# A change to a kernel

A Trainium2 kernel in raw Bass. Each change is traced through the code before it is run; then its result is given, and at the end why.

## The inputs

From the reference program:

~~~python
kernel_name = 'mk_seq_postln_d2_jaxref_r4_ad9d0a'
~~~

The reference program's inputs, by name, type and shape:

~~~text
L0_attn_x: float32 [2, 2048, 256]
L0_attn_ln1_g: float32 [256]
L0_attn_ln1_b: float32 [256]
L0_attn_in_proj_w: float32 [256, 1024]
L0_attn_conv_w: float32 [512, 1, 4]
L0_attn_conv_b: float32 [512]
L0_attn_x_proj_w: float32 [512, 32]
L0_attn_dt_proj_w: float32 [16, 512]
L0_attn_dt_proj_b: float32 [512]
L0_attn_A_log: float32 [512, 16]
L0_attn_D_skip: float32 [512]
L0_attn_out_proj_w: float32 [512, 256]
L0_attn_ln2_g: float32 [256]
L0_attn_ln2_b: float32 [256]
L0_attn_q_w: float32 [256, 256]
L0_attn_k_w: float32 [256, 64]
L0_attn_v_w: float32 [256, 64]
L0_attn_o_w: float32 [256, 256]
L0_attn_ln3_g: float32 [256]
L0_attn_ln3_b: float32 [256]
L0_attn_w1: float32 [256, 1024]
L0_attn_w2: float32 [1024, 256]
L0_attn_w3: float32 [256, 1024]
L0_ffn_centroids: float32 [8, 256]
L0_ffn_ln_g: float32 [256]
L0_ffn_ln_b: float32 [256]
L0_ffn_w1: float32 [8, 256, 1024]
L0_ffn_b1: float32 [8, 1024]
L0_ffn_w2: float32 [8, 1024, 256]
L0_ffn_b2: float32 [8, 256]
L1_attn_alpha: float32 []
L1_attn_Wq: float32 [256, 256]
L1_attn_bq: float32 [256]
L1_attn_Wk: float32 [256, 256]
L1_attn_bk: float32 [256]
L1_attn_Wv: float32 [256, 256]
L1_attn_bv: float32 [256]
L1_attn_W_o: float32 [16, 16, 16]
L1_attn_Wfc: float32 [256, 256]
L1_attn_bfc: float32 [256]
L1_ffn_w1: float32 [256, 1024]
L1_ffn_b1: float32 [1024]
L1_ffn_w2: float32 [1024, 256]
L1_ffn_b2: float32 [256]
~~~

## The kernel

This version passes the check below. Parts that the changes do not touch are left out, as marked.

~~~python
from contextlib import ExitStack
import numpy as np
import concourse.bass as bass
from concourse import mybir
F32 = mybir.dt.float32
BF16 = mybir.dt.bfloat16
I32 = mybir.dt.int32
U32 = mybir.dt.uint32
ALU = mybir.AluOpType
ACT = mybir.ActivationFunctionType
AX = mybir.AxisListType
P = 128
B, L, D = 2, 2048, 256
T = B * L
NT = T // P
TPB = L // P
KD = D // P
CH = 512
TPC = CH // P
NC = T // CH
EPS = 1e-5
DI, DS, DC = 512, 16, 4
ND = DI // P
H, DH = 16, 16
# ... lines 25 to 29 left out
FF = 1024
NF = FF // P
E = 8
CAP = T // E
WA_COLS, WB_COLS = 6144, 8192
class Chain:
    def __init__(self, eng, sem):
        self.eng, self.sem, self.n = eng, sem, 0
    def restart(self):
        self.eng.sem_clear(self.sem)
        self.n = 0
    def post(self, ins):
        ins.then_inc(self.sem, 1)
        self.n += 1
    def join(self):
        self.eng.wait_ge(self.sem, self.n)
# ... lines 46 to 48 left out
class Core:
    def __init__(self, nc, ctx, args, out):
        self.nc, self.ctx, self.a, self.out = nc, ctx, args, out
        sb = self.sb(ctx)
        self.X = sb("X", [P, NT, D], F32)
        self.WA = sb("WA", [P, WA_COLS], F32)
        self.WB = sb("WB", [P, WB_COLS], F32)
        self.ident = sb("ident", [P, P], F32)
        self.identb = sb("identb", [P, P], BF16)
        self.stats = sb("stats", [P, NT, 6], F32)
        self.mean = sb("mean", [P, NT], F32)
        self.rstd = sb("rstd", [P, NT], F32)
        self.lnt = sb("lnt", [P, 3, NT], F32)
        self.slots = sb("slots", [P, NT], U32)
        self.sorted = nc.dram_tensor("sorted", (T, D), F32, kind="Internal").ap()
        self.hidden = nc.dram_tensor("hidden", (T, D), F32, kind="Internal").ap()
        self.PS = ctx.enter_context(nc.psum_tensor("PS", [P, 8, CH], F32))
        self.chain_v = nc.alloc_semaphore("chain_v")
        self.chain_a = nc.alloc_semaphore("chain_a")
        self.first_sem = self.chain_a.num + 1
        self.stage_sems = []
        self.pool_sems = 0
    def sb(self, ctx):
        return lambda name, shape, dt: ctx.enter_context(self.nc.sbuf_tensor(name, shape, dt))
    def sem(self, name):
        self.stage_sems.append(
            self.nc.alloc_semaphore(name, num=self.first_sem + len(self.stage_sems)))
        return self.stage_sems[-1]
    def pool_dma_sem(self, name):
# ... lines 78 to 83 stand in the diff
            self.nc.release_semaphore(s)
        self.stage_sems = []
    def sems(self, stage, names):
        return [self.sem(f"{stage}_{n}") for n in names.split()]
def each_tile(eng, body, n=NT):
    with eng.Fori(0, n // 4) as i:
        for j in range(4):
            body(4 * i + j)
def row_stats(dve, k, tile, rows=None):
    return dve.bn_stats(k.stats[:, tile, :], k.X[:, tile, :] if rows is None else rows)
def tiles_of(first, n):
    return slice(first, first + n) if isinstance(first, int) else bass.ds(first, n)
def variances(dve, k, chain, var_ready, first=0, n=NT):
# ... lines 97 to 105 left out
    dve.scalar_tensor_tensor(out=v, in0=d, scalar=0.25, in1=v, op0=ALU.mult,
                             op1=ALU.add).then_inc(var_ready, 1)
def inverse_roots(dve, k, chain, std_ready, turn, first=0, n=NT):
    dve.wait_ge(std_ready, turn)
    chain(dve.reciprocal(k.rstd[:, tiles_of(first, n)], k.lnt[:, 0, 0:n]))
def finish_norm_dve(dve, k, chain, var_ready, std_ready, turn=1, first=0, n=NT):
    variances(dve, k, chain, var_ready, first, n)
    inverse_roots(dve, k, chain, std_ready, turn, first, n)
def finish_norm_act(act, k, var_ready, std_ready, turn=1, n=NT):
    act.wait_ge(var_ready, turn)
    act.activation(k.lnt[:, 0, 0:n], k.lnt[:, 2, 0:n], ACT.Sqrt).then_inc(std_ready, 1)
def normalised(dve, k, out, tile, rows=None):
    rows = k.X[:, tile, :] if rows is None else rows
    one = tiles_of(tile, 1)
    return dve.tensor_scalar(out, rows, k.mean[:, one], k.rstd[:, one], ALU.subtract, ALU.mult)
def load_weight(eng, dst, src, sem):
    eng.dma_start(dst, src.rearrange("(c p) n -> p c n", p=P)).then_inc(sem, 16)
def load_columns(eng, dst, src, sem):
    eng.dma_start(dst, src.rearrange("(c p) -> p c", p=P), allow_slow_non_contiguous=True)\
        .then_inc(sem, 16)
HALF = 2
MB = ND // HALF
# ... lines 128 to 130 left out
def w_uses():
    order = []
    for c in range(-2, NC + 1):
        for kind, q, n in (("conv", c + 1, ND), ("out", c - 1, TPC // 2), ("bc", c + 1, 1),
                           ("turn", c + 2, KD), ("dt", c + 1, ND), ("xs", c + 2, ND),
                           ("gp", c + 2, ND)):
# ... lines 137 to 141 left out
def stage_mamba(k):
    nc, a, X, PS = k.nc, k.a, k.X, k.PS
    with ExitStack() as ctx:
        sb = k.sb(ctx)
# ... lines 146 to 153 left out
        gb = sb("m_gb", [P, 2, KD], F32)
# ... lines 155 to 161 left out
        sel = sb("m_sel", [96, DS, P], BF16)
# ... lines 163 to 168 left out
        hn = sb("m_hn", [P, TPC, D], F32)
        hT = sb("m_hT", [P, KD, CH], F32)
# ... lines 171 to 186 left out
        use = w_uses()
        def bank(kind, q, m=0):
            return PS[:, 5 + use[kind, q, m] % 3, :]
        def full(eng, kind, q, m=0):
            eng.wait_ge(w_full, use[kind, q, m] + 1)
        def freed(kind, q, m=0):
# ... lines 193 to 200 left out
        with nc.Block() as block:
            @block.sync
            def _(sp):
# ... lines 204 to 236 left out
            def _(pool):
                pool.memset(sel[:, :, :], 0.0).then_inc(sel_zero, 1)
                pool.wait_ge(sel_zero, 1)
                for part in range(3):
                    rows = sel[32 * part:32 * part + 32, :, :]
# ... lines 242 to 588 left out
QB = 4
# ... lines 590 to 597 left out
    scores = [[(i, CH * c, min(CH, P * (i + 1) - CH * c), P * i - CH * c, P * (c == J), 0)
               for i in range(QB * J, QB * J + QB) for c in range(J + 1)] for J in range(NJ)]
# ... lines 600 to 603 left out
    scores, turned = [], []
# ... lines 605 to 618 left out
        scores, turned = causal_windows() if causal else band_windows()
        per = 1 if causal else 2
        rate, lead, build_lead, step = (4.2, 5, 5, 0.5) if causal else (2.0, 6, 6, 0.7)
        told, multiplied, projected, gap = (3, 6, 7, 0.7) if causal else (4.5, 8.5, 10, 0.9)
# ... lines 623 to 628 left out
        acts = []
        for n, (q, _) in enumerate(self.windows):
# ... lines 631 to 633 left out
        at, when, ended, began, reached = float("inf"), [], {}, {}, {}
# ... lines 635 to 654 left out
        need = []
# ... lines 656 to 666 left out
        for b, c, begin in reversed(prepared):
# ... lines 668 to 670 left out
        for kind, way in (("rows", 1), ("out", 1), (None, -1)):
# ... lines 672 to 682 left out
        self.use, self.item, self.source, ready = {}, {}, [], {}
# ... lines 684 to 707 left out
        self.order = [a[1:] for a in sorted(acts, key=lambda a: a[0])]
        self.items = len(self.item)
def stage_attention(k, causal):
    nc, a, X, PS = k.nc, k.a, k.X, k.PS
    nk = KV // 2 if causal else NHP
    tag = "g" if causal else "w"
    plan = Plan(causal)
    order, wins, first, use = plan.order, plan.windows, plan.first, plan.use
    per = 1 if causal else 2
    KRING = 2 * NJ if causal else NJ
    slots = 3 if causal else 4
# ... lines 719 to 721 left out
    with ExitStack() as ctx:
        sb = k.sb(ctx)
        QT = k.WB[0:KM, :].bitcast(BF16).rearrange("p (u h n) -> p u h n", u=QRING, h=NHP)
        o_w = k.WA[:, 0:4 * D].rearrange("p (g n) -> p g n", g=4)
        at = 4 * D
# ... lines 727 to 769 left out
        hT = sb(tag + "_hT", [P, 2, KD, CH], F32)
# ... lines 771 to 781 left out
            return nc.dram_tensor(tag + name, shape, dt, kind="Internal").ap()
# ... lines 783 to 824 left out
        with nc.Block() as block:
# ... lines 826 to 1165 left out
            def _(dve):
# ... lines 1167 to 1189 left out
                for what, *x in order:
# ... lines 1191 to 1197 left out
                    elif what == "parts":
                        q, = x
                        J = block_of(q)[1]
# ... lines 1201 to 1421 left out
def stage_mlp(k, kind):
    nc, a, X, PS = k.nc, k.a, k.X, k.PS
    swiglu, expert, gelu = (kind == x for x in ("swiglu", "expert", "gelu"))
    tag = "f" if gelu else kind[0]
    with ExitStack() as ctx:
        sb = k.sb(ctx)
        def weights(arena, at, c):
            return arena[:, at:at + 2048].rearrange("p (c n) -> p c n", c=c)
# ... lines 1430 to 1445 left out
        hn = sb(tag + "_hn", [P, 2, TPC, D], F32)
        hT = sb(tag + "_hT", [P, 2, KD, CH], F32)
        G = sb(tag + "_G", [P, NF, CH], F32)
        sa = sb(tag + "_sa", [P, 2, CH], F32)
        io = sb(tag + "_io", [P, 2, TPC, D], F32)
# ... lines 1451 to 1454 left out
        w_e, rows_in = ([k.sem(f"{tag}_{n}{u}") for u in range(2)] for n in ("w_e", "rows"))
        stored = k.pool_dma_sem(tag + "_stored") if expert else k.sem(tag + "_stored")
        gathered = [k.pool_dma_sem(f"{tag}_gathered{u}") for u in range(NT // TPC)] \
# ... lines 1458 to 1467 left out
        with nc.Block() as block:
# ... lines 1469 to 1551 left out
            def _(act):
# ... lines 1553 to 1570 left out
                def body(c, it, u, first, last):
                    for f in range(NF):
# ... lines 1573 to 1577 left out
                        else:
                            at = NF * c + f if expert else f
                            act.activation(G[:, f, :], PS[:, f % 2, :],
                                           ACT.Gelu_apprx_tanh if expert else ACT.Gelu,
                                           bias=b1[:, bass.ds(at, 1)]).then_inc(G_ready, 1)
# ... lines 1583 to 1593 left out
            def _(dve):
# ... lines 1595 to 1603 left out
                def rows(c, u):
                    for j in range(TPC):
                        tile = TPC * c + j
                        if swiglu:
                            ins = normalised(dve, k, hn[:, u, j, :], tile)
                        else:
                            ins = dve.tensor_scalar(hn[:, u, j, :], X[:, tile, :], 1.0, None,
                                                    ALU.mult)
                        ins.then_inc(hn_ready, 1)
                def body(c, it, u, first, last):
# ... lines 1614 to 1622 left out
                    for j in range(TPC):
                        tile = TPC * c + j
                        src = PS[:, 6 + j % 2, 0:D]
                        dve.wait_ge(down, TPC * c + j + 9)
                        if swiglu:
                            dve.wait_ge(x_sum, TPC * c + j + 1)
                            ins = dve.tensor_tensor(X[:, tile, :], src, io[:, u, j, :], ALU.add)
                        elif expert:
                            dve.wait_ge(freed, c + 1)
                            ins = dve.tensor_copy(io[:, u, j, :], src)
                        else:
                            ins = dve.tensor_tensor(X[:, tile, :], src, X[:, tile, :], ALU.add)
# ... lines 1635 to 1681 left out
            def _(pe):
                pe.sem_inc(down, 8)
                if not swiglu:
                    pe.wait_ge(b_in, 16 * (4 if expert else 2))
                    pe.wait_ge(ones_set, 1)
# ... lines 1687 to 1689 left out
                if not expert:
                    pe.wait_ge(w_in, 16 * (3 if swiglu else 2))
                def transpose(c, it, u):
                    if expert:
                        pe.wait_ge(rows_in[u], 16 * it + 16)
                    else:
                        pe.wait_ge(hn_ready, TPC * c + TPC)
                    for kd in range(KD):
                        for j in range(TPC):
                            mm = pe.transpose(PS[:, 4 + kd, P * j:P * j + P],
                                              hn[:, u, j, P * kd:P * kd + P], k.ident[:, :])
                        mm.then_inc(hnT, 1)
                def body(c, it, u, first, last):
                    if expert:
                        pe.wait_ge(w_e[u], 32 * it + 32)
                    pe.wait_ge(hT_ready, KD * c + KD)
                    for f in range(NF):
                        pe.wait_ge(G_ready, NF * c + f + 1)
                        if swiglu:
                            pe.wait_ge(silu, NF * c + f + 1)
# ... lines 1710 to 1715 left out
                        mm.then_inc(up, 1)
                    if not last:
                        transpose(c + 1, it if u == 0 else it + 1, 1 - u)
                    pe.wait_ge(G_ready, NF * c + NF + 2)
                    for j in range(TPC):
                        pe.wait_ge(x_out, TPC * c + j + 7)
                        dst = PS[:, 6 + j % 2, 0:D]
                        for f in range(NF):
                            mm = pe.matmul(dst, G[:, f, P * j:P * j + P], w2[u][:, f, :],
                                           start=(f == 0), stop=(f == NF - 1 and swiglu))
                        if not swiglu:
                            mm = pe.matmul(dst, ones_row[:, :], b2[:, c if expert else 0, :],
                                           start=False, stop=True)
                        mm.then_inc(down, 1)
                transpose(0, 0, 0)
# ... lines 1731 to 1752 stand in the diff
        low = sb("r_low", [P, E, NT], F32)
        neg = sb("r_neg", [P, E, NT], F32)
        fold = sb("r_fold", [P, E, NT], F32)
# ... lines 1756 to 1765 stand in the diff
        pick = sb("r_pick", [P, NT], BF16)
        run = sb("r_run", [P, NT], F32)
        reach = sb("r_reach", [P, FAN, NT], BF16)
# ... lines 1769 to 1828 stand in the diff
                                      PS[:, 2, 0:E * NT].rearrange("p (t e) -> p e t", e=E)))
                raw = score[:, :, :].bitcast(U32)
                chain(dve.tensor_scalar(bits[every], raw, 16, None, ALU.logical_shift_right))
                chain(dve.tensor_copy(high[every], bits[every]))
                chain(dve.tensor_scalar(bits[every], raw, 0xFFFF, None, ALU.bitwise_and))
                chain.post(dve.tensor_copy(low[every], bits[every]))
                chain.post(dve.tensor_scalar(neg[every], high[every], 32768.0, None, ALU.is_ge))
# ... lines 1836 to 1838 left out
                chain(dve.tensor_tensor(fold[every], fold[every], neg[every], ALU.mult))
                chain(dve.scalar_tensor_tensor(out=high[every], in0=high[every], scalar=32769.0,
                                               in1=fold[every], op0=ALU.add, op1=ALU.add))
                chain(dve.tensor_scalar(fold[every], low[every], -2.0, 65535.0, ALU.mult, ALU.add))
                chain(dve.tensor_tensor(fold[every], fold[every], neg[every], ALU.mult))
                chain(dve.scalar_tensor_tensor(out=low[every], in0=low[every], scalar=1.0,
                                               in1=fold[every], op0=ALU.add, op1=ALU.add))
# ... lines 1846 to 1896 stand in the diff
                    search(key[:, :])
                    take_above(key[:, :])
                    chain(dve.tensor_scalar(tie[:, :], key[:, :], found, None, ALU.is_equal))
                    chain(dve.tensor_tensor(key[:, :], low[:, e, :], tie[:, :], ALU.mult))
                    search(key[:, :])
# ... lines 1902 to 1973 stand in the diff
        for stage in stages:
            stage(core)
            core.end_stage()
def constants():
    p, q = np.arange(P)[:, None], np.arange(P)[None, :]
    f32 = np.float32
    rotation = f32(1.0) / np.power(f32(10000.0), np.arange(0, DH, 2, dtype=f32) / f32(DH))
# ... lines 1981 to 2006 left out
def kernel(**inputs):
# ... lines 2008 to 2011 left out
    for name, value in {**inputs, **constants()}.items():
# ... lines 2013 to 2015 left out
        args[name] = nc.dram_tensor(f"in_{name}", v.shape, mybir.dt.from_np(v.dtype),
# ... lines 2017 to 2021 left out
~~~

## The check

Each version is built for the chip and then run in the instruction-level simulator with its race detector on. The run must end, and the outputs must be finite and agree with the reference within bounds. A version can fail by a data race, a semaphore race, a deadlock, NaN or inf, wrong values, a read of memory that it has not written, or a refusal by the build. The simulator fills memory that was never written with NaN and refuses most reads of bytes that still belong to an earlier tile. The race detector takes semaphore waits and drains, with what follows from them, as order. Queue order serves between TensorE's matmuls and transposes, except in the row-tile case below; on another engine it does not order a compute instruction's write after an earlier compute instruction's read, whatever the distance. It also counts as data races, when nothing orders them, two engines on one PSUM bank and 32-partition quadrant, reads included; two matmuls from different row tiles of one tiling mode into one bank and quadrant; and two Pool instructions in which different Q7 cores both read or both write the same 16 partitions, the cores being counted from each operand's start partition. A wait on an engine's compute instruction covers its earlier compute instructions. Most reads of SBUF or PSUM bytes last written under another tensor's name are refused, padding included.

## Change 1, to the kernel above

~~~diff
--- before.py
+++ after.py
@@ -78,6 +78,8 @@
         self.pool_sems += 1
         return self.nc.alloc_semaphore(name, num=256 - self.pool_sems)
     def end_stage(self):
+        if not self.stage_sems:
+            return
         end = self.first_sem + len(self.stage_sems)
         self.nc.all_engine_barrier(sems_to_clear=range(self.first_sem, end))
         for s in self.stage_sems:
@@ -1731,22 +1733,47 @@
                 chunks(pe, body)
 def stage_swiglu(k):
     stage_mlp(k, "swiglu")
-def stage_experts(k):
-    stage_mlp(k, "expert")
 def stage_final(k):
     stage_mlp(k, "gelu")
 FAN = 15
 STEPS = (4096, 256, 16, 1)
+ASKS = 2 * (len(STEPS) + 1) + 2
+ROWS, COLS = CAP // 32 + 1, 32
+class ExpertPlan:
+    def __init__(self):
+        acts = []
+        for e in range(E):
+            told = ASKS * (e + 1) if e < E - 1 else ASKS * (E - 1) + 1
+            begin, unit = ASKS * (e + 1) + 7.5, ASKS / 17
+            acts += [(told + 2.5, "ids", e), (told + 2.6, "copy", e), (begin, "turn", e)]
+            acts += [(begin + unit * (1 + f), "up", e, f) for f in range(NF)]
+            for j in range(TPC):
+                acts += [(begin + unit * (9 + 2 * j + h), "down", e, j, h) for h in range(2)]
+                acts.append((begin + unit * (10 + 2 * j) + 0.05, "out", e, j))
+        acts += [(g, "ask", g) for g in range(ASKS * (E - 1) + 1)]
+        self.order = [a[1:] for a in sorted(acts, key=lambda a: a[0])]
+        asks = [i for i, a in enumerate(self.order) if a[0] == "ask"]
+        self.between = [self.order[p + 1:q] for p, q in zip([-1] + asks, asks)]
+        self.after = self.order[asks[-1] + 1:]
 def stage_route(k):
     nc, a, X, PS = k.nc, k.a, k.X, k.PS
+    plan = ExpertPlan()
     with ExitStack() as ctx:
         sb = k.sb(ctx)
+        w1, w2 = ([k.WB[:, 4096 * u + at:4096 * u + at + 2048].rearrange("p (c n) -> p c n", c=c)
+                   for u in range(2)] for at, c in ((0, KD), (2048, NF)))
+        G = k.WA[:, 0:NF * CH].rearrange("p (f n) -> p f n", f=NF)
+        XN = sb("r_XN", [P, NT, D], F32)
+        hn = sb("r_hn", [P, 2, TPC, D], F32)
+        hT = sb("r_hT", [P, 2, KD, CH], F32)
+        io = sb("r_io", [P, 2, TPC, D], F32)
         gb = sb("r_gb", [P, 2, KD], F32)
+        b1r = sb("r_b1r", [E * NF, P], F32)
+        b1 = sb("r_b1", [P, E * NF], F32)
+        b2 = sb("r_b2", [P, E, D], F32)
         cent = sb("r_cent", [E, D], F32)
         centT = sb("r_centT", [P, KD, E], F32)
-        hn = sb("r_hn", [P, 2, D], F32)
-        hT = sb("r_hT", [P, 2, KD, P], F32)
-        XN = sb("r_XN", [P, NT, D], F32)
+        sT = sb("r_sT", [E, 2, CH], F32)
         score = sb("r_score", [P, E, NT], F32)
         bits = sb("r_bits", [P, E, NT], U32)
         high = sb("r_high", [P, E, NT], F32)
@@ -1756,10 +1783,9 @@
         grid = sb("r_grid", [P, len(STEPS), FAN], F32)
         before = sb("r_before", [P, P], F32)
         onesb = sb("r_onesb", [P, P], BF16)
+        onesf = sb("r_onesf", [P, P], F32)
         ones = sb("r_ones", [P, NT], F32)
         left = sb("r_left", [P, NT], F32)
-        slot = sb("r_slot", [P, NT], F32)
-        base = sb("r_base", [P, 1], F32)
         key = sb("r_key", [P, NT], F32)
         tie = sb("r_tie", [P, NT], F32)
         sel = sb("r_sel", [P, NT], F32)
@@ -1769,60 +1795,173 @@
         count = sb("r_count", [P, FAN], BF16)
         hit = sb("r_hit", [P, FAN], F32)
         one = sb("r_one", [P, 8], F32)
+        rank_bits = sb("r_rank_bits", [P, 2, NT], U32)
+        rank = sb("r_rank", [P, 2, NT], F32)
+        counting = sb("r_counting", [P, NT], F32)
+        tile_row = sb("r_tile_row", [P, NT], F32)
+        own_row = sb("r_own_row", [P, 1], F32)
+        hot = sb("r_hot", [P, NT, ROWS], BF16)
+        hot_own = sb("r_hot_own", [P, NT, ROWS], BF16)
+        hot_tile = sb("r_hot_tile", [P, NT, ROWS], BF16)
+        hot_col = sb("r_hot_col", [P, NT, COLS], BF16)
+        ids = sb("r_ids", [ROWS, 2, COLS], U32)
+        idx = sb("r_idx", [P, E, TPC], U32)
         need, found, n_hit, total = (one[:, i:i + 1] for i in range(4))
-        (w_in, var_ready, std_ready, c_T, hn_ready, hnT, hT_ready, sc_mm, asked, told,
-         summed, ranked, slots_ready) = k.sems(
-            "r", "w_in var std c_T hn_ready hnT hT_ready sc_mm asked told summed ranked slots")
-        scattered = k.pool_dma_sem("r_scattered")
-        ASKS = 2 * (len(STEPS) + 1) + 1
+        listed = nc.dram_tensor("r_listed", (E, ROWS * COLS), U32, kind="Internal").ap()
+        (w_in, b_in, var_ready, std_ready, small_T, small_out, counted, ones_set, xn, hnT, hT_ready, sc_mm,
+         sc_out, sc_T, asked, told, ranked, hot_done, ids_mm, ids_out, xn_st, up, G_ready, down,
+         x_out, combined, stat, x_norm) = k.sems(
+            "r", "w_in b_in var std small_T small_out counted ones_set xn hnT hT_ready sc_mm "
+            "sc_out sc_T asked told ranked hot ids_mm ids_out xn_st up G_ready down "
+            "x_out combined stat x_norm")
+        w_e, list_st, list_in = ([k.sem(f"r_{n}{u}") for u in range(2)]
+                                 for n in ("w_e", "list_st", "list_in"))
+        h_in = [k.sem(f"r_h_in{c}") for c in range(NC)]
+        gathered, scattered = ([k.pool_dma_sem(f"r_{n}{u}") for u in range(2)]
+                               for n in ("gathered", "scattered"))
+        N_IN = 16 * 8
         with nc.Block() as block:
             @block.sync
             def _(sp):
                 for i, name in enumerate(("L0_ffn_ln_g", "L0_ffn_ln_b")):
                     load_columns(sp, gb[:, i, :], a[name], w_in)
-                for dst, src in ((cent[:, :], "L0_ffn_centroids"), (grid[:, :, :], "c_grid"),
-                                 (before[:, :], "c_before")):
-                    sp.dma_start(dst, a[src]).then_inc(w_in, 16)
+                for dst, src in ((cent[:, :], a["L0_ffn_centroids"]),
+                                 (before[:, :], a["c_before"]),
+                                 (grid[:, :, :], a["c_grid"]),
+                                 (b1r[:, :], a["L0_ffn_b1"].rearrange("e (f p) -> (e f) p", p=P))):
+                    sp.dma_start(dst, src).then_inc(w_in, 16)
+                b2x = a["L0_ffn_b2"].rearrange("(one e) d -> one e d", one=1)
+                for half in range(2):
+                    es = slice(E // 2 * half, E // 2 * half + E // 2)
+                    sp.dma_start(b2[:, es, :], b2x[:, es, :].broadcast_to([P, E // 2, D]))\
+                        .then_inc(w_in, 16)
+                w1x = a["L0_ffn_w1"].rearrange("e (c p) n -> e p c n", p=P)
+                w2x = a["L0_ffn_w2"].rearrange("e (c p) n -> e p c n", p=P)
+                def weights(e):
+                    if e >= 2:
+                        sp.wait_ge(down, TPC * (e - 1))
+                    sp.dma_start(w1[e % 2], w1x[e]).then_inc(w_e[e % 2], 16)
+                    sp.dma_start(w2[e % 2], w2x[e]).then_inc(w_e[e % 2], 16)
+                rows = k.sorted.rearrange("(c j p) d -> c p j d", p=P, j=TPC)
+                for c in range(NC):
+                    sp.wait_ge(xn, TPC * c + TPC)
+                    sp.dma_start(rows[c], XN[:, TPC * c:TPC * c + TPC, :]).then_inc(xn_st, 16)
+                for e in range(2):
+                    weights(e)
+                for e in range(E):
+                    if e >= 2:
+                        weights(e)
+                    sp.wait_ge(ids_out, e + 1)
+                    sp.dma_start(listed[e].rearrange("(a b) -> a b", b=COLS), ids[:, e % 2, :])\
+                        .then_inc(list_st[e % 2], 16)
+                    sp.wait_ge(list_st[e % 2], 16 * (e // 2 + 1))
+                    sp.dma_start(idx[:, e, :],
+                                 listed[e, 1:1 + CAP].rearrange("(p c) -> p c", c=TPC))\
+                        .then_inc(list_in[e % 2], 16)
+                hidden = k.hidden.rearrange("(c j p) d -> c p j d", p=P, j=TPC)
+                for u in range(2):
+                    sp.wait_ge(scattered[u], 16 * TPC * E // 2)
+                for c in range(NC):
+                    sp.dma_start(XN[:, TPC * c:TPC * c + TPC, :], hidden[c]).then_inc(h_in[c], 16)
             @block.gpsimd
             def _(pool):
-                for t in range(NT):
-                    if t == 0:
-                        pool.wait_ge(slots_ready, 1)
-                    pool.indirect_dma_start(
-                        k.sorted, bass.IndirectOffsetOnAxis(ap=k.slots[:, t:t + 1], axis=0),
-                        XN[:, t, :], None).then_inc(scattered, 16)
-                pool.wait_ge(scattered, 16 * NT)
+                def one_hots(e):
+                    pool.wait_ge(ranked, 2 * e + 1)
+                    if e:
+                        pool.wait_ge(ids_mm, e)
+                    pool.tensor_tensor(hot_tile[:, :, :], hot[:, :, :],
+                                       tile_row[:, :].unsqueeze(2).broadcast_to([P, NT, ROWS]),
+                                       ALU.mult).then_inc(hot_done, 1)
+                    pool.tensor_tensor(hot_own[:, :, :], hot[:, :, :],
+                                       own_row[:, :].unsqueeze(2).broadcast_to([P, NT, ROWS]),
+                                       ALU.mult).then_inc(hot_done, 1)
+                def gather(e):
+                    pool.wait_ge(list_in[e % 2], 16 * (e // 2 + 1))
+                    if e >= 2:
+                        pool.wait_ge(hnT, KD * (NC + e - 1))
+                    for c in range(TPC):
+                        pool.indirect_dma_start(
+                            hn[:, e % 2, c, :], None, k.sorted,
+                            bass.IndirectOffsetOnAxis(ap=idx[:, e, c:c + 1], axis=0))\
+                            .then_inc(gathered[e % 2], 16)
+                def scatter(e):
+                    for c in range(TPC):
+                        pool.wait_ge(x_out, TPC * e + c + 1)
+                        pool.indirect_dma_start(
+                            k.hidden, bass.IndirectOffsetOnAxis(ap=idx[:, e, c:c + 1], axis=0),
+                            io[:, e % 2, c, :], None).then_inc(scattered[e % 2], 16)
+                pool.memset(onesf[:, :], 1.0).then_inc(ones_set, 1)
+                pool.wait_ge(xn_st, 16 * NC)
+                for e in range(E):
+                    if e == E - 1:
+                        one_hots(e)
+                        gather(e - 1)
+                    elif e:
+                        gather(e - 1)
+                    if e >= 3:
+                        scatter(e - 3)
+                    if e < E - 1:
+                        one_hots(e)
+                gather(E - 1)
+                for e in range(E - 3, E):
+                    scatter(e)
             @block.scalar
             def _(act):
-                act.sem_inc(hT_ready, 2)
                 finish_norm_act(act, k, var_ready, std_ready)
-                act.wait_ge(w_in, 16 * 5)
-                with act.Fori(0, NT // 2) as it:
-                    for u in range(2):
-                        t = 2 * it + u
-                        act.wait_ge(hnT, t + 3)
-                        act.wait_ge(sc_mm, t + 1)
+                act.wait_ge(w_in, N_IN)
+                for c in range(NC + 1):
+                    if c < NC:
                         for kd in range(KD):
-                            e = act.activation(hT[:, u, kd, :], PS[:, u, P * kd:P * kd + P],
-                                               ACT.Identity, scale=gb[:, 0, kd:kd + 1],
-                                               bias=gb[:, 1, kd:kd + 1])
-                        e.then_inc(hT_ready, 1)
+                            act.wait_ge(hnT, KD * c + kd + 1)
+                            if c >= 2:
+                                act.wait_ge(sc_mm, c - 1)
+                            act.activation(hT[:, c % 2, kd, :], PS[:, 4 + 2 * (c % 2) + kd, :],
+                                           ACT.Identity, scale=gb[:, 0, kd:kd + 1],
+                                           bias=gb[:, 1, kd:kd + 1]).then_inc(hT_ready, 1)
+                    if c:
+                        act.wait_ge(sc_mm, c)
+                        if c >= 3:
+                            act.wait_ge(sc_T, c - 2)
+                        act.activation(sT[:, (c - 1) % 2, :], PS[0:E, (c - 1) % 2, :], ACT.Copy)\
+                            .then_inc(sc_out, 1)
+                act.wait_ge(small_out, 2)
+                for e in range(E):
+                    for kd in range(KD):
+                        act.wait_ge(hnT, KD * (NC + e) + kd + 1)
+                        act.activation(hT[:, e % 2, kd, :], PS[:, 4 + kd, :], ACT.Identity,
+                                       scale=gb[:, 0, kd:kd + 1],
+                                       bias=gb[:, 1, kd:kd + 1]).then_inc(hT_ready, 1)
+                    for f in range(NF):
+                        act.wait_ge(up, NF * e + f + 1)
+                        act.activation(G[:, f, :], PS[:, f % 2, :], ACT.Gelu_apprx_tanh,
+                                       bias=b1[:, NF * e + f:NF * e + f + 1]).then_inc(G_ready, 1)
+                finish_norm_act(act, k, var_ready, std_ready, 2)
+                act.wait_ge(x_norm, 1)
+                for t in range(NT // 2, NT):
+                    act.activation(X[:, t, :], X[:, t, :], ACT.Identity, scale=k.rstd[:, t:t + 1],
+                                   bias=left[:, t:t + 1])
             @block.vector
             def _(dve):
                 chain = Chain(dve, k.chain_v)
                 chain.restart()
                 finish_norm_dve(dve, k, chain, var_ready, std_ready)
-                dve.wait_ge(w_in, 16 * 5)
-                dve.wait_ge(c_T, 1)
-                dve.tensor_copy(centT[:, :, :], PS[:, 6, 0:KD * E].rearrange("p (c e) -> p c e", c=KD))\
-                    .then_inc(c_T, 1)
-                with dve.Fori(0, NT // 2) as it:
-                    for u in range(2):
-                        t = 2 * it + u
-                        dve.wait_ge(hnT, t + 1)
-                        normalised(dve, k, hn[:, u, :], t).then_inc(hn_ready, 1)
-                        normalised(dve, k, XN[:, t, :], t)
-                dve.wait_ge(sc_mm, NT + 2)
+                for t in range(NT):
+                    normalised(dve, k, XN[:, t, :], t).then_inc(xn, 1)
+                    if t == TPC:
+                        dve.wait_ge(w_in, N_IN)
+                        dve.tensor_reduce(total, before[:, :], AX.X, ALU.add).then_inc(counted, 1)
+                        dve.wait_ge(small_T, 3)
+                        dve.tensor_copy(centT[:, :, :], PS[:, 3, 0:KD * E]
+                                        .rearrange("p (c e) -> p c e", c=KD)).then_inc(small_out, 1)
+                        dve.tensor_copy(b1[:, :], PS[:, 3, 64:64 + E * NF]).then_inc(small_out, 1)
+                        dve.tensor_copy(counting[:, :], PS[:, 3, 128:128 + NT])\
+                            .then_inc(small_out, 1)
+                        dve.wait_ge(small_out, 3)
+                        dve.tensor_scalar(tile_row[:, :], counting[:, :], float(P), None, ALU.mult)
+                        dve.wait_ge(counted, 1)
+                        dve.tensor_scalar(own_row[:, :], total, -1.0, float(P - 1), ALU.mult,
+                                          ALU.add)
+                dve.wait_ge(sc_T, NC)
                 every = (slice(None),) * 3
                 chain.restart()
                 chain(dve.tensor_copy(score[every],
@@ -1846,51 +1985,85 @@
                 chain.post(dve.memset(ones[:, :], 1.0))
                 chain.post(dve.memset(onesb[:, :], 1.0))
                 chain.post(dve.memset(left[:, :], 1.0))
-                chain.post(dve.memset(slot[:, :], 0.0))
-                chain.post(dve.memset(base[:, :], -1.0))
                 chain.join()
-                def give_slots(turn):
+                def copy_ids(e):
+                    dve.wait_ge(ids_mm, e + 1)
+                    if e >= 2:
+                        dve.wait_ge(list_st[e % 2], 16 * (e // 2))
+                    dve.tensor_copy(ids[:, e % 2, :], PS[0:ROWS, 3, 256:256 + COLS])\
+                        .then_inc(ids_out, 1)
+                def add_bias(e, j):
+                    dve.wait_ge(down, TPC * e + j + 1)
+                    if e >= 2:
+                        dve.wait_ge(scattered[e % 2], 16 * TPC * (e // 2))
+                    dve.tensor_tensor(io[:, e % 2, j, :], PS[:, 6 + j % 2, 0:D], b2[:, e, :],
+                                      ALU.add).then_inc(x_out, 1)
+                def meanwhile(acts):
+                    for what, *x in acts:
+                        if what == "copy":
+                            copy_ids(*x)
+                        elif what == "out":
+                            add_bias(*x)
+                asks = [0]
+                def ask(ins):
+                    ins.then_inc(asked, 1)
+                    asks[0] += 1
+                    meanwhile(plan.between[asks[0] - 1])
+                    dve.wait_ge(told, asks[0])
+                def search(keys):
+                    chain(dve.memset(found, 1.0))
+                    for i, step in enumerate(STEPS):
+                        chain(dve.scalar_tensor_tensor(
+                            out=reach[:, :, :],
+                            in0=keys.unsqueeze(1).broadcast_to([P, FAN, NT]), scalar=found,
+                            in1=grid[:, i, :].unsqueeze(2).broadcast_to([P, FAN, NT]),
+                            op0=ALU.subtract, op1=ALU.is_ge))
+                        with nc.allow_low_precision(reason="counts up to 32 are exact"):
+                            ask(dve.tensor_reduce(count[:, :], reach[:, :, :], AX.X, ALU.add))
+                        chain(dve.tensor_scalar(hit[:, :], PS[:, 2, 0:FAN], need, None,
+                                                ALU.is_ge))
+                        chain(dve.tensor_reduce(n_hit, hit[:, :], AX.X, ALU.add))
+                        chain(dve.scalar_tensor_tensor(
+                            out=found, in0=n_hit, scalar=float(step), in1=found,
+                            op0=ALU.mult, op1=ALU.add))
+                def take_above(keys):
+                    chain(dve.tensor_scalar(run[:, :], keys, found, None, ALU.is_gt))
+                    chain.post(dve.tensor_tensor(sel[:, :], sel[:, :], run[:, :], ALU.add))
+                    ask(dve.tensor_copy(pick[:, :], run[:, :]))
+                    chain(dve.tensor_reduce(total, PS[:, 2, 32:32 + NT], AX.X, ALU.add))
+                    chain(dve.tensor_tensor(need, need, total, ALU.subtract))
+                def rank_taken(e):
                     chain(dve.tensor_tensor_scan(run[:, :], ones[:, :], sel[:, :], 0.0, ALU.mult,
                                                  ALU.add))
-                    dve.tensor_copy(total, run[:, NT - 1:NT]).then_inc(summed, 1)
-                    dve.wait_ge(ranked, turn)
-                    chain(dve.tensor_copy(n_hit, PS[:, 4, 0:1]))
-                    chain(dve.tensor_scalar(run[:, :], run[:, :], n_hit, base[:, :], ALU.add,
-                                            ALU.add))
-                    chain(dve.tensor_tensor(run[:, :], run[:, :], sel[:, :], ALU.mult))
-                    chain.post(dve.tensor_tensor(slot[:, :], slot[:, :], run[:, :], ALU.add))
+                    ask(dve.tensor_copy(total, run[:, NT - 1:NT]))
                     chain.post(dve.tensor_tensor(left[:, :], left[:, :], sel[:, :], ALU.subtract))
-                    chain.post(dve.tensor_scalar(base[:, :], base[:, :], float(CAP), None, ALU.add))
+                    chain(dve.tensor_copy(n_hit, PS[:, 3, 0:1]))
+                    chain(dve.scalar_tensor_tensor(out=run[:, :], in0=run[:, :], scalar=n_hit,
+                                                   in1=sel[:, :], op0=ALU.add, op1=ALU.mult))
+                    chain(dve.tensor_copy(rank_bits[:, 0, :], run[:, :]))
+                    chain(dve.tensor_scalar(rank_bits[:, 1, :], rank_bits[:, 0, :], 5, None,
+                                            ALU.logical_shift_right))
+                    chain(dve.tensor_copy(rank[:, 0, :], rank_bits[:, 1, :]))
+                    chain.post(dve.scalar_tensor_tensor(
+                        out=rank[:, 1, :], in0=rank[:, 0, :], scalar=-float(COLS), in1=run[:, :],
+                        op0=ALU.mult, op1=ALU.add))
+                    if e:
+                        dve.wait_ge(hot_done, 2 * e)
+                        dve.wait_ge(ids_mm, e)
+                    dve.tensor_tensor(hot[:, :, :],
+                                      rank[:, 0, :].unsqueeze(2).broadcast_to([P, NT, ROWS]),
+                                      counting[:, 0:ROWS].unsqueeze(1)
+                                      .broadcast_to([P, NT, ROWS]), ALU.is_equal)\
+                        .then_inc(ranked, 1)
                     chain.join()
-                with dve.Fori(0, E - 1) as e:
+                    dve.tensor_tensor(hot_col[:, :, :],
+                                      rank[:, 1, :].unsqueeze(2).broadcast_to([P, NT, COLS]),
+                                      counting[:, 0:COLS].unsqueeze(1)
+                                      .broadcast_to([P, NT, COLS]), ALU.is_equal)\
+                        .then_inc(ranked, 1)
+                    dve.wait_ge(ranked, 2 * e + 2)
+                for e in range(E - 1):
                     chain.restart()
-                    asks = [0]
-                    def ask(ins):
-                        ins.then_inc(asked, 1)
-                        asks[0] += 1
-                        dve.wait_ge(told, ASKS * e + asks[0])
-                    def search(keys):
-                        chain(dve.memset(found, 1.0))
-                        for i, step in enumerate(STEPS):
-                            chain(dve.scalar_tensor_tensor(
-                                out=reach[:, :, :],
-                                in0=keys.unsqueeze(1).broadcast_to([P, FAN, NT]), scalar=found,
-                                in1=grid[:, i, :].unsqueeze(2).broadcast_to([P, FAN, NT]),
-                                op0=ALU.subtract, op1=ALU.is_ge))
-                            with nc.allow_low_precision(reason="counts up to 32 are exact"):
-                                ask(dve.tensor_reduce(count[:, :], reach[:, :, :], AX.X, ALU.add))
-                            chain(dve.tensor_scalar(hit[:, :], PS[:, 0, 0:FAN], need, None,
-                                                    ALU.is_ge))
-                            chain(dve.tensor_reduce(n_hit, hit[:, :], AX.X, ALU.add))
-                            chain(dve.scalar_tensor_tensor(
-                                out=found, in0=n_hit, scalar=float(step), in1=found,
-                                op0=ALU.mult, op1=ALU.add))
-                    def take_above(keys):
-                        chain(dve.tensor_scalar(run[:, :], keys, found, None, ALU.is_gt))
-                        chain.post(dve.tensor_tensor(sel[:, :], sel[:, :], run[:, :], ALU.add))
-                        ask(dve.tensor_copy(pick[:, :], run[:, :]))
-                        chain(dve.tensor_reduce(total, PS[:, 1, 0:NT], AX.X, ALU.add))
-                        chain(dve.tensor_tensor(need, need, total, ALU.subtract))
                     chain.post(dve.memset(need, float(CAP)))
                     chain.post(dve.memset(sel[:, :], 0.0))
                     chain(dve.tensor_tensor(key[:, :], high[:, e, :], left[:, :], ALU.mult))
@@ -1902,72 +2075,144 @@
                     take_above(key[:, :])
                     chain(dve.tensor_scalar(tie[:, :], key[:, :], found, None, ALU.is_equal))
                     ask(dve.tensor_copy(pick[:, :], tie[:, :]))
-                    chain(dve.tensor_tensor_scan(run[:, :], ones[:, :], PS[:, 1, 0:NT], 0.0,
+                    chain(dve.tensor_tensor_scan(run[:, :], ones[:, :], PS[:, 2, 32:32 + NT], 0.0,
                                                  ALU.mult, ALU.add))
-                    chain(dve.tensor_tensor(run[:, :], run[:, :], PS[:, 1, 0:NT], ALU.subtract))
-                    chain(dve.tensor_tensor(run[:, :], run[:, :], PS[:, 3, 0:NT], ALU.add))
+                    chain(dve.tensor_tensor(run[:, :], run[:, :], PS[:, 2, 32:32 + NT],
+                                            ALU.subtract))
+                    chain(dve.tensor_tensor(run[:, :], run[:, :], PS[:, 3, 32:32 + NT], ALU.add))
                     chain(dve.tensor_scalar(run[:, :], run[:, :], need, None, ALU.is_lt))
                     chain(dve.tensor_tensor(run[:, :], run[:, :], tie[:, :], ALU.mult))
                     chain(dve.tensor_tensor(sel[:, :], sel[:, :], run[:, :], ALU.add))
-                    give_slots(e + 1)
-                    assert asks[0] == ASKS, asks
+                    rank_taken(e)
+                    assert asks[0] == ASKS * (e + 1), asks
                 chain.restart()
                 chain(dve.tensor_scalar(sel[:, :], left[:, :], 1.0, None, ALU.mult))
-                give_slots(E)
-                dve.tensor_copy(k.slots[:, :], slot[:, :]).then_inc(slots_ready, 1)
+                rank_taken(E - 1)
+                meanwhile(plan.after)
+                for t in range(NT):
+                    dve.wait_ge(h_in[t // TPC], 16)
+                    dve.scalar_tensor_tensor(out=X[:, t, :], in0=X[:, t, :], scalar=2.0,
+                                             in1=XN[:, t, :], op0=ALU.mult, op1=ALU.add)\
+                        .then_inc(combined, 1)
+                    if t:
+                        dve.wait_ge(combined, t)
+                        row_stats(dve, k, t - 1).then_inc(stat, 1)
+                dve.wait_ge(combined, NT)
+                row_stats(dve, k, NT - 1).then_inc(stat, 1)
+                chain.restart()
+                dve.wait_ge(stat, NT)
+                finish_norm_dve(dve, k, chain, var_ready, std_ready, 2)
+                chain(dve.scalar_tensor_tensor(out=left[:, :], in0=k.mean[:, :], scalar=-1.0,
+                                               in1=k.rstd[:, :], op0=ALU.mult, op1=ALU.mult))
+                dve.sem_inc(x_norm, 1)
+                for t in range(NT // 2):
+                    normalised(dve, k, X[:, t, :], t)
             @block.tensor
             def _(pe):
-                pe.sem_inc(hnT, 2)
-                pe.sem_inc(sc_mm, 2)
-                pe.wait_ge(w_in, 16 * 5)
-                for kd in range(KD):
-                    mm = pe.transpose(PS[:, 6, E * kd:E * kd + E], cent[:, P * kd:P * kd + P],
-                                      k.ident[0:E, 0:E])
-                mm.then_inc(c_T, 1)
-                pe.wait_ge(c_T, 2)
-                def turn_rows(t, u):
-                    pe.wait_ge(hn_ready, t + 1)
-                    pe.wait_ge(hT_ready, t + 1)
+                def turn(src, bank):
                     for kd in range(KD):
-                        mm = pe.transpose(PS[:, u, P * kd:P * kd + P],
-                                          hn[:, u, P * kd:P * kd + P], k.ident[:, :])
-                    mm.then_inc(hnT, 1)
-                def scores(t, u):
-                    pe.wait_ge(hT_ready, t + 3)
-                    for kd in range(KD):
-                        mm = pe.matmul(PS[:, 2, bass.ds(E * t, E)], hT[:, u, kd, :],
-                                       centT[:, kd, :], start=(kd == 0), stop=(kd == KD - 1),
-                                       skip_group_check=True)
-                    mm.then_inc(sc_mm, 1)
-                turn_rows(0, 0)
-                with pe.Fori(0, NT // 2 - 1) as it:
-                    for u in range(2):
-                        turn_rows(2 * it + u + 1, 1 - u)
-                        scores(2 * it + u, u)
-                turn_rows(NT - 1, 1)
-                scores(NT - 2, 0)
-                scores(NT - 1, 1)
-                def taken_before(turn):
-                    pe.wait_ge(summed, turn)
-                    pe.matmul(PS[:, 4, 0:1], before[:, :], total, start=True, stop=True)\
-                        .then_inc(ranked, 1)
-                with pe.Fori(0, E - 1) as e:
-                    asks = [0]
-                    def tell(bank, ones_or_before, what):
-                        asks[0] += 1
-                        pe.wait_ge(asked, ASKS * e + asks[0])
-                        pe.matmul(bank, ones_or_before, what, start=True, stop=True)\
-                            .then_inc(told, 1)
-                    for _ in range(2):
-                        for _ in STEPS:
-                            tell(PS[:, 0, 0:FAN], onesb[:, :], count[:, :])
-                        tell(PS[:, 1, 0:NT], onesb[:, :], pick[:, :])
-                    pe.wait_ge(asked, ASKS * e + ASKS)
-                    pe.matmul(PS[:, 1, 0:NT], onesb[:, :], pick[:, :], start=True, stop=True)
-                    pe.matmul(PS[:, 3, 0:NT], before[:, :], tie[:, :], start=True, stop=True)\
-                        .then_inc(told, 1)
-                    taken_before(e + 1)
-                taken_before(E)
+                        for j in range(TPC):
+                            mm = pe.transpose(PS[:, bank + kd, P * j:P * j + P],
+                                              src[:, j, P * kd:P * kd + P], k.ident[:, :])
+                        mm.then_inc(hnT, 1)
+                for c in range(NC + 2):
+                    if c < NC:
+                        pe.wait_ge(xn, TPC * c + TPC)
+                        if c >= 2:
+                            pe.wait_ge(hT_ready, KD * (c - 1))
+                        turn(XN[:, TPC * c:TPC * c + TPC, :], 4 + 2 * (c % 2))
+                    if c == 0:
+                        pe.wait_ge(w_in, N_IN)
+                        for kd in range(KD):
+                            mm = pe.transpose(PS[:, 3, E * kd:E * kd + E],
+                                              cent[:, P * kd:P * kd + P], k.ident[0:E, 0:E])
+                        mm.then_inc(small_T, 1)
+                        pe.transpose(PS[:, 3, 64:64 + E * NF], b1r[:, :],
+                                     k.ident[0:E * NF, 0:E * NF]).then_inc(small_T, 1)
+                        pe.wait_ge(ones_set, 1)
+                        pe.matmul(PS[:, 3, 128:128 + NT], onesf[:, :], before[:, 0:NT],
+                                  start=True, stop=True).then_inc(small_T, 1)
+                        pe.wait_ge(small_out, 1)
+                    if 1 <= c <= NC:
+                        pe.wait_ge(hT_ready, KD * c)
+                        if c >= 3:
+                            pe.wait_ge(sc_out, c - 2)
+                        for kd in range(KD):
+                            mm = pe.matmul(PS[0:E, (c - 1) % 2, :], centT[:, kd, :],
+                                           hT[:, (c - 1) % 2, kd, :], start=(kd == 0),
+                                           stop=(kd == KD - 1))
+                        mm.then_inc(sc_mm, 1)
+                    if c >= 2:
+                        pe.wait_ge(sc_out, c - 1)
+                        for j in range(TPC):
+                            t = TPC * (c - 2) + j
+                            mm = pe.transpose(PS[:, 2, E * t:E * t + E],
+                                              sT[:, c % 2, P * j:P * j + P], k.ident[0:E, 0:E])
+                        mm.then_inc(sc_T, 1)
+                def tell(g):
+                    e, i = divmod(g, ASKS)
+                    if e == E - 1:
+                        i = ASKS - 1
+                    pe.wait_ge(asked, g + 1)
+                    if i == ASKS - 1:
+                        mm = pe.matmul(PS[:, 3, 0:1], before[:, :], total, start=True, stop=True)
+                    elif i in (len(STEPS), 2 * len(STEPS) + 1):
+                        mm = pe.matmul(PS[:, 2, 32:32 + NT], onesb[:, :], pick[:, :], start=True,
+                                       stop=True)
+                    elif i == 2 * len(STEPS) + 2:
+                        pe.matmul(PS[:, 2, 32:32 + NT], onesb[:, :], pick[:, :], start=True,
+                                  stop=True)
+                        mm = pe.matmul(PS[:, 3, 32:32 + NT], before[:, :], tie[:, :], start=True,
+                                       stop=True)
+                    else:
+                        mm = pe.matmul(PS[:, 2, 0:FAN], onesb[:, :], count[:, :], start=True,
+                                       stop=True)
+                    mm.then_inc(told, 1)
+                for what, *x in plan.order:
+                    if what == "ask":
+                        tell(*x)
+                    elif what == "ids":
+                        e, = x
+                        pe.wait_ge(ranked, 2 * e + 2)
+                        pe.wait_ge(hot_done, 2 * e + 2)
+                        if e:
+                            pe.wait_ge(ids_out, e)
+                        for t in range(NT):
+                            for part in (hot_own, hot_tile):
+                                mm = pe.matmul(PS[0:ROWS, 3, 256:256 + COLS], part[:, t, :],
+                                               hot_col[:, t, :],
+                                               start=(t == 0 and part is hot_own),
+                                               stop=(t == NT - 1 and part is hot_tile))
+                        mm.then_inc(ids_mm, 1)
+                    elif what == "turn":
+                        e, = x
+                        pe.wait_ge(gathered[e % 2], 16 * TPC * (e // 2 + 1))
+                        turn(hn[:, e % 2, :, :], 4)
+                    elif what == "up":
+                        e, f = x
+                        if f == 0:
+                            pe.wait_ge(hT_ready, KD * (NC + e + 1))
+                            pe.wait_ge(w_e[e % 2], 32 * (e // 2 + 1))
+                        if e or f >= 2:
+                            pe.wait_ge(G_ready, NF * e + f - 1)
+                        for kd in range(KD):
+                            mm = pe.matmul(PS[:, f % 2, :], w1[e % 2][:, kd, P * f:P * f + P],
+                                           hT[:, e % 2, kd, :], start=(kd == 0),
+                                           stop=(kd == KD - 1))
+                        mm.then_inc(up, 1)
+                    elif what == "down":
+                        e, j, h = x
+                        if j == 0 and h == 0:
+                            pe.wait_ge(G_ready, NF * e + NF)
+                        if h == 0 and (e or j >= 2):
+                            pe.wait_ge(x_out, TPC * e + j - 1)
+                        for f in range(NF // 2 * h, NF // 2 * h + NF // 2):
+                            mm = pe.matmul(PS[:, 6 + j % 2, 0:D], G[:, f, P * j:P * j + P],
+                                           w2[e % 2][:, f, :], start=(f == 0), stop=(f == NF - 1))
+                        if h:
+                            mm.then_inc(down, 1)
+def stage_experts(k):
+    pass
 def program(nc, args, out, stages):
     with ExitStack() as ctx:
         core = Core(nc, ctx, args, out)
~~~

### Trace

1. The diff, hunk by hunk.
 - `end_stage` returns early when `stage_sems` is empty.
 - `stage_experts` becomes a no-op, and `ExpertPlan` is a sorted list of acts.
 - `stage_route` buffers: `G` in WA; `w1`, `w2` in WB; `XN`, `hn`, `hT`, `io`, `b1`, `b2`, `sT`, `hot*`, `ids`, `idx`; 28 named semaphores plus per-slot ones.
 - SP loads weights, stores `XN`, round-trips the id lists and reloads `hidden`.
 - Pool builds one-hots, gathers and scatters. ACT does gains, score copies and Gelu.
 - DVE does the search, rank, id copies, bias and combine. PE runs `plan.order`.
 - PSUM banks: 0/1 scores and `up`; 2 score transposes and answers; 3 small constants, tie counts, rank and ids; 4..7 turns; 6/7 `down`.

2. Names and space. The names string holds 28 words and the tuple 28 targets. The large buffers are X 32, WA 24, WB 32, XN 32, hn 8, hT 8, io 8, b2 8 and sT 4 KiB, about 156 KiB. The hot tables are small (ROWS = 512/32+1 = 17, so 32·17·2 = 1088 bytes each, and 2048 for `hot_col`). This is far below about 208 KiB.

3. Input count. SP issues 2 + 4 + 2 = 8 DMAs on `w_in`, and `N_IN = 16 * 8` matches.

4. Scoring loop. At c=2 PE waits `hT_ready` 2, then turns chunk 2 into banks 4/5, which chunk 0 used. ACT writes `hT[c%2]` after `sc_mm >= c-1`. `sT[(c-1)%2]` is rewritten after `sc_T >= c-2`, which is chunk c-3 of the same parity. At c=9 PE waits `sc_out` 8, so banks 0/1 are free before the first `up`. DVE reads bank 2 after `sc_T` 8, and PE's next write there waits `asked` 1. These are ordered.

5. Constants. Does bank 3 clash early? PE posts `small_T` three times, and DVE waits 3 before copying. PE's next bank 3 write comes only after an ask posted later by DVE. Assuming `before` is the strict prefix matrix its use implies, column sums give 0..31 for `counting` and 127 minus the row sum gives `own_row`. The values 0..127 and 128·t are exact in BF16.

6. List arithmetic. Ranks run 1..512, giving row 0..16 and column rank−32·row. Unselected tokens fall into cell 0, and `listed[e, 1:1 + CAP]` skips it. Shapes and indices fit.

7. Ring reuse. `gather(e)` for e>=2 waits `hnT` KD·(NC+e−1), which is the turn of e−2. `add_bias` waits `scattered[e % 2]` at 64·(e//2), all scatters of the same parity before. `weights(e)` waits `down` 4(e−1), so expert e−2 is done. `up` at f waits `G_ready` 8e+f−1, which frees bank f%2. `down` waits `x_out` 4e+j−1, which frees bank 6+j%2. Each closes on its wait.

8. Can the in-order queues deadlock? Pool iteration e=3 issues `gather(2)`, then `scatter(0)`, then `one_hots(3)`. `scatter(0)` needs `x_out` 4, whose act sits at 19.5+16·0.706+0.05 = 30.8, before expert 3's rank. At the end, `one_hots(7)` precedes `gather(6)`, and `rank_taken(7)` needs `told` 85, `ids_mm` 7 (ids of 6) and `hot_done` 14. No cycle appears.

9. Bank 3 in the steady state. For expert e below 6, `told = ASKS * (e + 1)`, and "ids" sorts at told+2.5, after ask 12(e+1)+2. Take e=0: asks 12, 13, 14 precede the ids act at 14.5. DVE's last bank 3 read for expert 0 is `chain(dve.tensor_copy(n_hit, PS[:, 3, 0:1]))`, before `ranked` 2, which PE waits for. DVE's next reads are `copy_ids(0)`, behind `ids_mm`, then the tie read after ask 22. PE's next bank 3 write, in tell 22, follows `copy_ids`, since DVE posts ask 22 later. Ordered for every expert whose successor runs a full search.

10. The last trip. Asks are `range(ASKS * (E - 1) + 1)`, 0..84. Expert 7 has no search: its only ask, 84, is the rank ask. For e=6, told = 84 and "ids" 6 sorts at 86.5. No ask 85 or 86 exists to separate them. PE's order from 84 is `tell(84)`, up(5,6) at 84.44, up(5,7) at 85.15, down(5,0,0) at 85.85, then ids 6.
 `tell(84)` has i = ASKS−1, writes `PS[:, 3, 0:1]` and increments `told` to 85. DVE then leaves `ask`, subtracts into `left`, and reads `PS[:, 3, 0:1]` into `n_hit`.

11. Is that read ordered against the ids 6 matmuls, which write `PS[0:ROWS, 3, 256:256 + COLS]`? The waits of ids 6 are `ranked` 14, `hot_done` 14 and `ids_out` 6. `ranked` 14 is posted at the end of `rank_taken(6)`, before DVE posts ask 84. `hot_done` 14 comes from `one_hots(6)`, which needs `ranked` 13. `ids_out` 6 is `copy_ids(5)`, during expert 6's search. The acts between wait `G_ready` 45, 46 and 48 and `x_out` 19 (add_bias(4,2)), all independent of expert 7's `n_hit` copy.
 In the other direction, the copy waits only `told` 85. DVE's `ids_mm` 7 wait comes afterwards, before writing `hot`. So neither side waits for the other.

12. Do they share bank and quadrant? The copy reads partitions 0..127 of bank 3; the ids write partitions 0..16, quadrant 0. Columns 0 and 256 differ, but the Trainium skill's PSUM page says a TensorE write and a VectorE read collide per bank and 32-partition quadrant even at disjoint columns, and the hardware does not arbitrate. The check counts this as a data race.

13. Remaining places. Ids 7 at 87.5 waits `ranked` 16, so it follows `n_hit`. `XN` reload follows all scatters. The combine waits `h_in`, `combined` and `stat`, and ACT starts its half after `x_norm`, which follows a joined chain. Chain's call body and the reference are left out; no verdict rests on them.

14. Weighing. One unordered pair stands: DVE's `n_hit` read of bank 3 in `rank_taken(E - 1)` against PE's ids 6 accumulation in bank 3, quadrant 0. It follows from the semaphore graph and needs no particular timing for a detector of order. No earlier fault was found, so the forecast is a refusal by the race detector as a PSUM bank conflict.

Verdict before the run: it fails with a data race (chance of passing: 9 in 100).

### Result

The version failed with a data race.

~~~text
PsumBankConflict: PSUM bank conflict (core 0): PE WRITE(PS) and the earlier DVE READ(PS) both use PSUM bank 3, partitions 0-31, and nothing orders them: the earlier instruction is DVE instruction #3324 and engine PE is only synchronized with DVE instructions through #3322.
Prior Instruction I-26441 : DVE TensorCopy out=[dt.float32@r_one_set+2:[[8, 128], [1, 1]]] in=[dt.float32@PS_set+1536:[[4096, 128], [1, 1]]]  update:S[chain_v]++1
Current Instruction I-27796 :  PE Matmult wait:S[r_ids_out]>=6 out=[dt.float32@PS_set+1792:[[4096, 17], [1, 32]]] in=[dt.bfloat16@r_hot_col_set:[[1024, 128], [1, 32]], dt.bfloat16@r_hot_own_set:[[544, 128], [1, 17]]] start_tensor_calc=True stop_tensor_calc=False tile_size=(128, 32) tile_position=(0, 0) 
~~~

## Trying a fix

Steps 10 to 12 found it: DVE #3324 is expert 7's `n_hit` read; the Matmult at `r_ids_out` 6 opens ids 6, synchronized only through #3322. Moving ids 6 before ask 84 lets `told` 85 cover it; waiting for `ranked` 15 instead would deadlock on `ids_mm` 7.

~~~diff
--- before.py
+++ after.py
@@ -1746,5 +1746,6 @@
             told = ASKS * (e + 1) if e < E - 1 else ASKS * (E - 1) + 1
             begin, unit = ASKS * (e + 1) + 7.5, ASKS / 17
-            acts += [(told + 2.5, "ids", e), (told + 2.6, "copy", e), (begin, "turn", e)]
+            listing = told - 0.1 if e == E - 2 else told + 2.5
+            acts += [(listing, "ids", e), (told + 2.6, "copy", e), (begin, "turn", e)]
             acts += [(begin + unit * (1 + f), "up", e, f) for f in range(NF)]
             for j in range(TPC):
~~~

Ids 6 now sorts at 83.9. Its `ranked` 14 precedes ask 84, and `hot_done` 14 needs only earlier work, so no cycle should form. `told` 85 then orders its writes before the `n_hit` read. The copy stays after expert 7's rank; `tell(84)` writes only column 0, leaving the list's data. Counts and space are unchanged. The remaining risk is a later fault in gathers, scatters or the combine, hidden until now. Chance of passing: 79 in 100.

The patched version passed the check.

The run confirms that nothing in the patched version trips the check, with ids 6 placed before ask 84; it was not run on a chip. The patch cures the fault: `told` 85 now follows the ids 6 matmuls. It gives up answering ask 84 before `hot_done` 14 arrives, and the overlap of ids 6 with what DVE does for expert 7's rank between that answer and its wait for `ids_mm` 7. The other ids keep their places, and the printed lines show no other place to mend.

## Why change 1 failed

The deciding rule is the check's bank-and-quadrant rule, with which the Trainium skill's page "PSUM — Partial Sum Buffer" agrees. Before the change the rank answer had bank 4 to itself. For earlier experts of the change, `ranked` covers the read and no rank answer falls between rank and ids.

By that page a chip does not arbitrate: an overlap would raise an error and mostly give the reader wrong data. Whether the two overlap there was not run.

The trace in hindsight. The forecast of the trace was right, and steps 10 to 12 decided it. Recounted and found right: 28 names, 156 KiB, 12 asks, the sort keys 84.44, 85.15, 85.85 and 86.5, and the waits `G_ready` 45, 46, 48 and `x_out` 19. Step 5 guessed at the contents of `before`, and step 13 leaned on the left-out chain call; neither bears on the fault. The patched version, which differs only in where ids 6 is placed, settles that nothing else in the change trips the check.

To carry over. When a software-pipelined plan lets a PSUM bank serve two purposes, trace the last, shortened trip separately: the asks that order the bank's writer behind its reader may be missing there, and disjoint columns do not help within one bank and 32-partition quadrant.
